# A change to a kernel

A Trainium2 kernel in raw Bass. Each change is traced through the code before it is run; then its result is given, and at the end why.

## The inputs

The reference program's inputs, by name, type and shape:

~~~text
L0_attn_x: float32 [4, 512, 128]
L0_attn_W_in: float32 [128, 128]
L0_attn_b_in: float32 [128]
L0_attn_log_A: float32 [128]
L0_attn_B_vec: float32 [128]
L0_attn_C: float32 [128, 128]
L0_attn_D: float32 [128]
L0_ffn_w_gate: float32 [352, 128]
L0_ffn_w_up: float32 [352, 128]
L0_ffn_w_down: float32 [128, 352]
L1_attn_Wq: float32 [128, 1024]
L1_attn_Wk: float32 [128, 1024]
L1_attn_Wv: float32 [128, 1024]
L1_attn_pre_proj: float32 [16, 16]
L1_attn_post_proj: float32 [16, 16]
L1_attn_mem_k: float32 [16, 16, 64]
L1_attn_mem_v: float32 [16, 16, 64]
L1_attn_Wo: float32 [1024, 128]
L1_attn_bo: float32 [128]
L1_ffn_w12: float32 [8, 256, 128]
L1_ffn_w3: float32 [8, 128, 128]
L1_ffn_shared_w1: float32 [512, 128]
L1_ffn_shared_w2: float32 [512, 128]
L1_ffn_shared_w3: float32 [128, 512]
L1_ffn_router_w: float32 [8, 128]
L1_ffn_expert_bias: float32 [8]
~~~

## The kernel

This version passes the check below. Parts that the changes do not touch are left out, as marked.

~~~python
import concourse.bass as bass
from concourse import mybir
from contextlib import ExitStack
F32 = mybir.dt.float32
I32 = mybir.dt.int32
BF16 = mybir.dt.bfloat16
ALU = mybir.AluOpType
ACT = mybir.ActivationFunctionType
AX = mybir.AxisListType
P = 128
B, T, D = 4, 512, 128
TT = T // P
FI, QB = 352, 16
FCH = [(0, 128), (128, 128), (256, 96)]
H, DH, MEM, TOPK = 16, 64, 16, 64
# ... lines 16 to 19 left out
NE, RH, SH = 8, 128, 4
UNITS = NE + SH
W = MEM + T
NT = [MEM + P * (t + 1) for t in range(TT)]
OFF = [sum(NT[:t]) for t in range(TT)]
STOT = sum(NT)
HEADS = B * H
TURNS = [(t, jt) for jt in range(TT) for t in range(jt, TT)]
DOWN = 2.0 ** -64
HIDDEN = -2.0 ** -4
LOW = -3e38
# ... lines 31 to 37 left out
SAMPLE = (48, 128)
# ... lines 39 to 51 left out
def mixed_layers_kernel(nc, xT, W_in, b_in, log_A, B_vec, Cm, Dv, w_gate, w_up, w_down, WqT, WkT, WvT,
                        pre, post, memkT, memvT, Wo, bo, w12T, w3T, s1T, s2T, s3T, rwT, ebias, steer, outT):
    ctx = ExitStack()
    with ctx:
        def sb(name, shape, dt=F32):
            return ctx.enter_context(nc.sbuf_tensor(name, shape, dt))
# ... lines 58 to 60 left out
        def sem(name):
            if name not in names:
                names[name] = ctx.enter_context(nc.semaphore(name))
            return names[name]
# ... lines 65 to 68 left out
        causal = sb("causal", [P, W])
        earlier = sb("earlier", [P, NE, NE])
        onehot = sb("onehot", [3 * NE, NE, P], BF16)
# ... lines 72 to 78 stand in the diff
        wd_raw = sb("wd_raw", [P, FI])
        guT = sb("guT", [P, 2, FI])
        wdT = sb("wdT", [P, 3, D])
# ... lines 82 to 86 left out
        mk_s = sb("mk_s", [P, C, MEM])
        mv_s = sb("mv_s", [P, C, MEM])
        mixed = sb("mixed", [P, 2 * PAIRS])
        turned_heads = [mixed[:, PAIRS * i:PAIRS * i + PAIRS] for i in range(2)]
        per_head = [sb(f"per_head{i}", [P, H, HD]) for i in range(2)]
        AT, G = per_head[0][:, :, 0:D], per_head[0][:, :, D:HD]
        Bw, UmT = per_head[1][:, :, 0:D], per_head[1][:, :, D:HD]
        um_turned = sb("um_turned", [P, H, MEM])
        heads_store = [nc.dram_tensor(f"heads_store{i}", [P, H * HD], F32, kind="Internal").ap() for i in range(2)]
        mixed_store = [nc.dram_tensor(f"mixed_store{i}", [P, PAIRS], F32, kind="Internal").ap() for i in range(2)]
        Um = sb("Um", [P, 2, D])
        w12_s = sb("w12_s", [P, NE, 2 * RH])
        w3_s = sb("w3_s", [P, NE, D])
# ... lines 100 to 102 left out
        rw_s = sb("rw_s", [P, NE])
        eb_s = sb("eb_s", [P, NE])
        xr = sb("xr", [P, B, T])
        xn = sb("xn", [P, B, T])
# ... lines 107 to 113 stand in the diff
        hqT = turned[:, 0:6, :].rearrange("p (a k) n -> p a k n", a=2)
        diag = turned[:, 0:B, :]
        diag3 = [turned[:, i, :] for i in (6, 0, 1, 2)]
        Y = [sb(f"Y{i}", [P, W]) for i in range(2)]
        U_st = [turned[:, 3 + i, :].rearrange("p (t d) -> p t d", t=TT) for i in range(2)]
# ... lines 119 to 127 stand in the diff
        def tiles_of(flat):
            return [flat[:, OFF[t]:OFF[t] + NT[t]] for t in range(TT)]
        y = [tiles_of(mixed_flat[:, STOT * i:STOT * i + STOT]) for i in range(2)]
        near = tiles_of(mixed_flat[:, 2 * STOT:3 * STOT])
        steer_s = sb("steer_s", [P, 12, TT])
        size = [sb(f"size{i}", [P, TT]) for i in range(2)]
# ... lines 134 to 145 stand in the diff
        odd2 = sb("odd2", [P, 2 * WIN])
        top = sb("top", [P, TT, WIN])
        further = sb("further", [P, TT, WIN])
        pick = sb("pick", [P, TT, 2 * WIN])
        vk_far = sb("vk_far", [P, TT])
        picked_top = sb("picked_top", [P, TT, WIN])
        vk = sb("vk", [P, TT])
        yk = sb("yk", [P, TT])
# ... lines 154 to 160 stand in the diff
        score = sb("score", [P, RT, NE])
# ... lines 162 to 168 stand in the diff
        gT = [x[0:3 * NE, 0:T] for x in unread]
        mo_s = Ex[0][:, 0:2, 0:T]
        mo_h = Ex[1][:, 0:2, 0:T]
        bA = pb("bA", 512)
# ... lines 173 to 178 left out
        scores_in = [bA[:, 0:NT[0]], bA[:, OFF[1]:OFF[1] + NT[1]], bBC[:, 0:NT[2]], bBC[:, 512 - MEM:1024]]
        hits_in = bA[0:1, 512 - 2 * TT * WIN:512].rearrange("p (t k) -> p t k", t=TT)
        steer_p = bA[:, OFF[2]:OFF[2] + TT]
        vk_p = bA[:, OFF[2] + TT:OFF[2] + 2 * TT]
# ... lines 183 to 187 left out
        mm = nc.tensor.matmul
        loads = {
# ... lines 190 to 197 left out
            "w_mix": [(spread_heads[i][H * k:H * k + H, H * k:H * k + H], w) for i, w in enumerate((pre, post)) for k in range(PART)],
# ... lines 199 to 203 left out
        def _(sp):
# ... lines 205 to 229 left out
            for b in range(B):
                sp.wait_ge(sem("out_ready"), b + 1)
                sp.dma_start(outT[b, :, :], xc[:, b, :]).then_inc(sem("stored"), 16)
            sp.wait_ge(sem("stored"), 16 * B)
        @block.tensor
        def _(pe):
# ... lines 236 to 268 left out
            def means(q, sequences):
                for b in sequences:
# ... lines 271 to 274 left out
                    mm(quad[b], mean_w[:, :], xr[:, b, :], start=True, stop=True).then_inc(sem("ln_mean"), 1)
            def deviations(q):
# ... lines 277 to 281 left out
                for b in range(B):
                    pe.wait_ge(sem("ln_diag"), B * q + b + 1)
                    mm(quad[b], ones_w[:, :], diag[:, b, :], start=True, stop=True).then_inc(sem("ln_wide"), 1)
# ... lines 285 to 288 left out
            for b in range(B):
                pe.wait_ge(sem("ln_out"), b + 1)
                mm(quad[b], win_s[:, :], xn[:, b, :], start=True, stop=True).then_inc(sem("u_done"), 1)
# ... lines 292 to 294 left out
            for b in range(B):
                pe.wait_ge(sem("scan_done"), b + 1)
                if b == 3:
                    pe.wait_ge(sem("res_ready"), 1)
                mm(octo[4 + b % 3], c_s[:, :], xc[:, b, :], start=True, stop=True).then_inc(sem("y_ssm"), 1)
# ... lines 300 to 316 left out
            def gate_up(b, tiles):
                pe.wait_ge(sem("xqT_copied"), b + 1)
                for t in tiles:
# ... lines 320 to 323 left out
                    mm(quad[2 + i % 2][:, 0:FI], sq[:, b, t * P:t * P + P], guT[:, 1, :], start=True, stop=True).then_inc(sem("gu_done"), 1)
            for b in range(B):
# ... lines 326 to 331 left out
                for t in range(TT):
                    last = nc.tensor.transpose(octo[4 + b % 3][:, t * P:t * P + P], xc[:, b, t * P:t * P + P], ident[:, :])
# ... lines 334 to 336 left out
            def mean3(b):
                pe.wait_ge(sem("res_ready"), B + b + 1)
                mm(ln3_bank[b], mean_w[:, :], xr[:, b, :], start=True, stop=True).then_inc(sem("ln_mean"), 1)
            def var3(b):
                pe.wait_ge(sem("ln_sq"), 2 * B + b + 1)
                for t in range(TT):
                    last = mm(ln3_bank[b][:, t:t + 1], sq[:, b, t * P:t * P + P], mean_w[:, 0:1], start=True, stop=True)
                last.then_inc(sem("ln_var"), 1)
            def wide3(b):
                pe.wait_ge(sem("ln_diag"), 2 * B + b + 1)
                mm(ln3_bank[b], ones_w[:, :], diag3[b], start=True, stop=True).then_inc(sem("ln_wide"), 1)
            def down(b):
# ... lines 349 to 352 left out
                for k, (o, n) in enumerate(FCH):
                    for t in range(TT):
                        last = nc.tensor.transpose(banks[k][0:n, t * P:t * P + P], h_tok[b][:, t, o:o + n], ident[:, :])
                    last.then_inc(sem("hqT_done"), 1)
                pe.wait_ge(sem("hqT_copied"), 3 * b + 3)
                for k, (o, n) in enumerate(FCH):
                    last = mm(out[:, :], wdT[0:n, k, :], hqT[0:n, b % 2, k, :], start=k == 0, stop=k == 2)
# ... lines 360 to 394 stand in the diff
                    a = MEM + jt * P
                    last = mm(bFGI[:, k * P:k * P + P], Ex[g % 2][:, t, a:a + P], spread[:, t, :], start=True, stop=True)
                last.then_inc(sem("turned_all"), 1)
            def values(g):
                b, h = divmod(g, H)
                u = U_st[g % 2]
                pe.wait_ge(sem("u_copied"), g + 1)
# ... lines 402 to 405 left out
                for jt in range(TT):
                    n = T - jt * P
                    last = mm(bH[:, jt * P:T], u[:, jt, :], PT[:, at:at + n], start=h + jt == 0, stop=False)
                    at += n
                last.then_inc(sem("pv_done"), 1)
            def found(g):
                pe.wait_ge(sem("pick_ready"), g + 1)
                mm(hits_in, ones_w[:, 0:1], pick[:, :, :], start=True, stop=True).then_inc(sem("hits_ready"), 1)
            def turn_memory(b):
                pe.wait_ge(sem("mem_ready"), H * (b + 1))
                pe.wait_ge(sem("pt_copied"), H * (b + 1))
                for i in range(2):
                    for t in range(TT):
                        last = nc.tensor.transpose(bFGI[:, i * T + t * P:i * T + t * P + P], mem_w[:, t, 8 * i:8 * i + 8, :], ident[:, :])
                last.then_inc(sem("memT_done"), 1)
            def memory_values(b):
                pe.wait_ge(sem("memT_copied"), b + 1)
                for i in range(2):
                    last = mm(bH[:, :], Um[:, i, :], memT[:, i, :], start=False, stop=i == 1)
# ... lines 425 to 427 left out
            for b in range(B):
# ... lines 429 to 438 left out
                if b == B - 1:
                    pe.wait_ge(sem("h_tok_done"), TT * B)
                    mix(1)
                    pe.wait_ge(sem("mix_copied"), 11)
                    pe.wait_ge(sem("mix_back0"), 16 * PART)
# ... lines 444 to 450 stand in the diff
                    pe.wait_ge(sem("mix_copied"), 10)
                    mean3(0)
            mean3(1)
            mean3(2)
            def mean4(b):
                pe.wait_ge(sem("sum_taken"), b + 1)
                mm(ln4_bank[b], mean_w[:, :], xr[:, b, :], start=True, stop=True).then_inc(sem("ln_mean"), 1)
            def var4(b):
                pe.wait_ge(sem("ln_sq"), 3 * B + b + 1)
                for t in range(TT):
                    last = mm(ln4_bank[b][:, t:t + 1], sq[:, b, t * P:t * P + P], mean_w[:, 0:1], start=True, stop=True)
                last.then_inc(sem("ln_var"), 1)
            def wide4(b):
                pe.wait_ge(sem("ln_diag"), 3 * B + b + 1)
                mm(ln4_bank[b], ones_w[:, :], diag4[b], start=True, stop=True).then_inc(sem("ln_wide"), 1)
            def route(b):
                pe.wait_ge(sem("ln_out"), 3 * B + b + 1)
                for t in range(TT):
                    last = mm(bE[:, (TT * b + t) * NE:(TT * b + t + 1) * NE], xn[:, b, t * P:t * P + P], rw_s[:, :], start=True, stop=True)
                last.then_inc(sem("route_done"), 1)
            def turn_gates(b):
# ... lines 472 to 474 left out
                for t in range(TT):
                    last = mm(octo[4][0:3 * NE, t * P:t * P + P], gates[:, TT * b + t, :], ident_h[:, :], start=True, stop=True)
                last.then_inc(sem("gT_done"), 1)
            def up(i):
# ... lines 479 to 482 left out
                if u >= SH:
# ... lines 484 to 487 left out
                    mm(octo[4 + i % 2], onehot[:, e, :], gT[b % 2][:, :], start=True, stop=True)
                else:
                    w1, w2 = s1_s[:, u * P:u * P + P], s2_s[:, u * P:u * P + P]
                mm(half_bank[i % 2][0], w1, xn[:, b, :], start=True, stop=True)
                mm(half_bank[i % 2][1], w2, xn[:, b, :], start=True, stop=True).then_inc(sem("mo_up"), 1)
            def down4(i):
                b, u = unit(i)
                if u == 0 and b >= 2:
                    pe.wait_ge(sem("out_ready"), b - 1)
                pe.wait_ge(sem("mo_ready"), i + 1)
# ... lines 498 to 504 stand in the diff
                    turn_weights(g - 1)
                if g == HEADS:
                    wide4(0)
                    wide4(1)
# ... lines 509 to 527 stand in the diff
                        wide3(b)
# ... lines 529 to 535 stand in the diff
                    mean4(0)
                    mean4(1)
                if g == HEADS - 1:
# ... lines 539 to 560 left out
        def _(act):
            cp = ACT.Copy
            jobs = enumerate(mix_jobs())
            def head_copies(i):
# ... lines 565 to 568 left out
                for half in range(2):
                    act.wait_ge(sem(f"heads_done{half}"), 3 * i + 3)
                    nc.scalar.activation(per_head[i][:, half:H:2, D:HD], octo[4 + 2 * half][:, 0:C * MEM].rearrange("p (h m) -> p h m", h=C), cp).then_inc(sem("heads_copied"), 1)
# ... lines 572 to 582 left out
            def squares(q, sequences):
                for b in sequences:
                    act.wait_ge(sem("ln_xc"), B * q + b + 1)
                    nc.scalar.activation(sq[:, b, :], xc[:, b, :], ACT.Square).then_inc(sem("ln_sq"), 1)
# ... lines 587 to 599 left out
            nc.scalar.activation(negA[:, :], vecs[:, 1:2], ACT.Exp).then_inc(sem("expA"), 1)
            act.wait_ge(sem("bB_ready"), 1)
            for b in range(B):
                act.wait_ge(sem("u_done"), b + 1)
                nc.scalar.activation(sq[:, b, :], quad[b], ACT.Identity, scale=vecs[:, 2:3], bias=bB[:, :]).then_inc(sem("scan_in_ready"), 1)
# ... lines 605 to 608 left out
            for b in range(B):
                act.wait_ge(sem("xt_done"), b + 1)
                nc.scalar.activation(xc[:, b, :], quad[b], cp).then_inc(sem("x_tok_ready"), 1)
            act.wait_ge(sem("w4_turned"), 1)
            for i in range(2):
                nc.scalar.activation(guT[:, i, :], quad[i][:, 0:FI], cp)
# ... lines 615 to 618 left out
            def silus(b, tiles):
                for i in (TT * b + t for t in tiles):
                    act.wait_ge(sem("gu_done"), i + 1)
                    nc.scalar.activation(hsilu[:, i % 2, :], quad[i % 2][:, 0:FI], ACT.Silu).then_inc(sem("hsilu_ready"), 1)
            for b in range(B):
# ... lines 624 to 626 left out
                nc.scalar.activation(sq[:, b, :], octo[4 + b % 3], cp).then_inc(sem("xqT_copied"), 1)
# ... lines 628 to 634 left out
            def key_copy(g):
                act.wait_ge(sem("y_done"), g + 1)
                if g >= 2:
                    act.wait_ge(sem("s_done"), 3 * (g - 1))
                nc.scalar.activation(Y[g % 2][:, MEM:W], bE[:, :], cp).then_inc(sem("y_copied"), 1)
            def first_tally(g):
# ... lines 641 to 659 stand in the diff
                if g >= 2:
                    act.wait_ge(sem("turned_all"), g - 1)
# ... lines 662 to 669 stand in the diff
                    act.wait_ge(sem("pv_done"), g)
                nc.scalar.activation(PT, bFGI[:, 0:P * len(TURNS)], cp).then_inc(sem("pt_copied"), 1)
            def value_copy(g):
                act.wait_ge(sem("projected"), g + 1)
                if g >= 2:
                    act.wait_ge(sem("pv_done"), g - 1)
                nc.scalar.activation(U_st[g % 2], bE[:, :].rearrange("p (t d) -> p t d", t=TT), cp).then_inc(sem("u_copied"), 1)
            def memory_copies(b):
                act.wait_ge(sem("memT_done"), b + 1)
                nc.scalar.activation(memT, bFGI[:, 0:2 * T].rearrange("p (i n) -> p i n", i=2), cp).then_inc(sem("memT_copied"), 1)
            mix_copy(1)
            silus(1, (0, 1))
            for b in range(B):
# ... lines 683 to 692 left out
                if b == B - 1:
                    mix_copy(1)
                    key_copy(0)
                hidden_copies(b)
            def roots(first, end):
# ... lines 698 to 729 stand in the diff
                if g == HEADS - 1:
                    roots(0, 2)
            roots(2, 3)
            for i in range(B * UNITS):
# ... lines 734 to 738 left out
                if b % 2 and u == SH - 1:
                    for k in (b - 1, b):
                        act.wait_ge(sem("gT_done"), k + 1)
                        nc.scalar.activation(gT[k % 2][:, :], octo[4][0:3 * NE, :], cp).then_inc(sem("gT_copied"), 1)
# ... lines 743 to 746 left out
                if i == 5:
                    act.wait_ge(sem("route_done"), B)
                    nc.scalar.activation(score[:, :, :], bE[:, 0:RT * NE].rearrange("p (t e) -> p t e", t=RT), ACT.Sigmoid).then_inc(sem("score_ready"), 1)
        @block.vector
        def _(dve):
# ... lines 752 to 788 left out
            V.memset(least[:, :], LEAST)
            V.memset(ones_w[:, :], 1.0).then_inc(sem("const_ready"), 1)
            def centre(q, sequences):
                for b in sequences:
                    dve.wait_ge(sem("ln_mean"), B * q + b + 1)
                    V.tensor_tensor(xc[:, b, :], xr[:, b, :], quad[b], ALU.subtract).then_inc(sem("ln_xc"), 1)
            def deviation(q, b, bank):
                r = rstd[:, TT * b:TT * b + TT]
                dve.wait_ge(sem("ln_var"), B * q + b + 1)
                V.tensor_scalar(r, bank[:, 0:TT], EPS, None, ALU.add)
                dve.drain()
                V.reciprocal(r, r).then_inc(sem("ln_inv"), 1)
            def normed(q, b, bank):
                dve.wait_ge(sem("ln_wide"), B * q + b + 1)
                V.tensor_tensor(xn[:, b, :], xc[:, b, :], bank, ALU.mult).then_inc(sem("ln_out"), 1)
            def scale(q):
# ... lines 805 to 809 left out
            scale(0)
            dve.wait_ge(sem("w_small"), LOADED["w_small"])
            V.tensor_tensor(bB[:, :], vecs[:, 0:1], vecs[:, 2:3], ALU.mult).then_inc(sem("bB_ready"), 1)
# ... lines 813 to 823 stand in the diff
                dve.wait_ge(sem("y_ssm"), b + 1)
                V.tensor_tensor(xr[:, b, :], xr[:, b, :], octo[4 + b % 3], ALU.add).then_inc(sem("res_ready"), 1)
# ... lines 826 to 841 left out
            quantise(wd_raw[:, :], FI).then_inc(sem("wq4_ready"), 1)
            dve.drain()
            def centre4(b):
                dve.wait_ge(sem("ln_mean"), 3 * B + b + 1)
                V.tensor_tensor(xc[:, b, :], xr[:, b, :], ln4_bank[b], ALU.subtract).then_inc(sem("ln_xc"), 1)
            def hidden(b, tiles):
                for t in tiles:
                    i = TT * b + t
                    dve.wait_ge(sem("hsilu_ready"), i + 1)
                    V.tensor_tensor(h_tok[b][:, t, :], hsilu[:, i % 2, :], quad[2 + i % 2][:, 0:FI], ALU.mult).then_inc(sem("h_tok_done"), 1)
            for b in range(B):
# ... lines 853 to 856 left out
                quant_step(xc[:, b, :], T)
                if b == 3:
                    hidden(0, (2, 3))
                quant_round(xc[:, b, :], T).then_inc(sem("xq_ready"), 1)
                dve.drain()
            def down_add(b):
                dve.wait_ge(sem("down_done"), b + 1)
                V.tensor_tensor(xr[:, b, :], xr[:, b, :], (bE if b < B - 1 else bH)[:, :], ALU.add).then_inc(sem("res_ready"), 1)
            def centre3(b):
                dve.wait_ge(sem("ln_mean"), 2 * B + b + 1)
                V.tensor_tensor(xc[:, b, :], xr[:, b, :], ln3_bank[b], ALU.subtract).then_inc(sem("ln_xc"), 1)
            for b in range(B):
                h_all, n_all = h_tok[b].rearrange("p t f -> p (t f)"), TT * FI
# ... lines 870 to 883 left out
                    deviation(2, 0, ln3_bank[0])
                quant_round(h_all, n_all).then_inc(sem("hq_ready"), 1)
# ... lines 886 to 916 stand in the diff
                V.tensor_scalar(flips[:, :], away[:, :].bitcast(I32), REST, TWO, ALU.bitwise_or, ALU.bitwise_xor).then_inc(sem("flips_ready"), 1)
                dve.wait_ge(sem("flips_ready"), g + 1)
                for t in (3, 2, 1, 0):
                    dve.wait_ge(sem("y_ready"), TT * g + 4 - t)
# ... lines 921 to 926 left out
            def read_hits(g):
                dve.wait_ge(sem("hits_ready"), g + 1)
                with nc.allow_low_precision(reason="whole numbers up to 512"):
                    V.tensor_reduce(hits[:, TT:TT + 1], hits_in[:, :, 0:WIN], AX.XY, ALU.add).then_inc(sem("hits_added"), 1)
                    V.tensor_reduce(hits[:, 0:TT], hits_in, AX.X, ALU.add).then_inc(sem("hits_read"), 1)
            def redo_missed(g):
                dve.wait_ge(sem("hits_added"), g + 1)
                dve.wait_ge(sem("hits_read"), g + 1)
                with dve.If(dve.value_load(hits[0:1, TT:TT + 1]) < TT * P):
                    for t in range(TT):
                        V.match_replace(near[t], top[:, t, :], near[t], LOW)
                    with nc.allow_low_precision(reason="whole numbers up to 512"):
                        V.tensor_reduce(hits[:, TT + 1:TT + 2], hits[:, 0:TT], AX.X, ALU.add)
# ... lines 940 to 943 left out
                    V.tensor_tensor(further[:, :, :], pick[:, :, WIN:2 * WIN], further[:, :, :], ALU.mult)
# ... lines 945 to 953 left out
                    with dve.If(dve.value_load(hits[0:1, TT + 1:TT + 2]) < TT * P):
# ... lines 955 to 958 left out
                        with dve.Fori(0, TOPK // WIN):
                            for t in range(TT):
                                with dve.If(per_tile[t] < P):
# ... lines 962 to 964 left out
                                    V.match_replace(near[t], top_all[:, :], near[t], LOW)
                                    dve.drain()
            def keep(g):
                for t in range(TT):
                    dve.wait_ge(sem("exp_done"), TT * g + t + 1)
                    V.scalar_tensor_tensor(Ex[g % 2][:, t, 0:NT[t]], y[g % 2][t], yk[:, t:t + 1], Ex[g % 2][:, t, 0:NT[t]],
                                           ALU.is_ge, ALU.mult, accum_out=rsum[:, t:t + 1]).then_inc(sem("kept"), 1)
                dve.wait_ge(sem("kept"), TT * (g + 1))
                V.reciprocal(rinv[g % 2][:, :], rsum[:, :]).then_inc(sem("p_ready"), 1)
            def take_sum(b):
                dve.wait_ge(sem("att_done"), b + 1)
                V.scalar_tensor_tensor(xr[:, b, :], bH[:, :], vecs[:, 4:5], xr[:, b, :], ALU.add, ALU.add).then_inc(sem("sum_taken"), 1)
            def pick_tops(g):
                dve.wait_ge(sem("pick_ready"), g + 1)
                dve.wait_ge(sem("topped"), 2 * g + 2)
                V.tensor_tensor(picked_top[:, :, :], pick[:, :, 0:WIN], top[:, :, :], ALU.mult).then_inc(sem("top_picked"), 1)
            def add_tops(g):
                dve.wait_ge(sem("top_picked"), g + 1)
                V.tensor_reduce(vk_p, picked_top[:, :, :], AX.X, ALU.add).then_inc(sem("vk_ready"), 1)
# ... lines 984 to 991 stand in the diff
                if there:
                    flip(g)
                    nearest(g, (3, 2))
                    nearest(g, (1, 0))
                    if g == 0:
                        for b in range(1, B):
# ... lines 998 to 1021 stand in the diff
                if there:
# ... lines 1023 to 1030 stand in the diff
                if g == HEADS - 2:
                    centre4(0)
                    centre4(1)
                if g == HEADS - 1:
                    deviation(3, 0, ln4_bank[0])
                    deviation(3, 1, ln4_bank[1])
            def route(b):
                rows = slice(TT * b, TT * b + TT)
                V.tensor_tensor(sbias[:, rows, :], score[:, rows, :], eb_s[:, :].unsqueeze(1).broadcast_to((P, TT, NE)), ALU.add)
                dve.drain()
                other = sbias[:, rows, :].unsqueeze(2).broadcast_to((P, TT, NE, NE))
                mine = sbias[:, rows, :].unsqueeze(3).broadcast_to((P, TT, NE, NE))
# ... lines 1043 to 1045 left out
                V.tensor_tensor(cmpe, cmpe, earlier[:, :, :].unsqueeze(1).broadcast_to((P, TT, NE, NE)), ALU.mult)
                dve.drain()
                V.tensor_tensor(cmpg, cmpg, cmpe, ALU.add)
                dve.drain()
                V.tensor_reduce(rank[:, :, :], cmpg, AX.X, ALU.add)
            def weigh_experts(b):
                rows = slice(TT * b, TT * b + TT)
                V.scalar_tensor_tensor(gate[:, :, :], rank[:, :, :], 2.0, score[:, rows, :], ALU.is_lt, ALU.mult)
                dve.drain()
                high, middle, low = (gates[:, rows, NE * i:NE * i + NE] for i in range(3))
# ... lines 1056 to 1062 left out
            def add_out(b):
                dve.wait_ge(sem("mo_down"), last_unit(b) + 1)
                V.tensor_tensor(xc[:, b, :], xr[:, b, :], octo[6 + b % 2], ALU.add).then_inc(sem("out_ready"), 1)
# ... lines 1066 to 1101 left out
        def _(pool):
            Gp = nc.gpsimd
            for w in spread_heads:
                last = Gp.memset(w[:, :], 0.0)
            last.then_inc(sem("heads_zeroed"), 1)
            Gp.memset(ident[:, :], 0.0)
            Gp.memset(causal[:, :], 0.0)
            Gp.memset(earlier[:, :, :], 1.0)
            Gp.memset(onehot[:, :, :], 0.0)
            pool.drain()
            Gp.affine_select(out=ident[:, :], in_=ident[:, :], compare_op=ALU.not_equal, fill=1.0, base=0,
                             pattern=[[-1, P]], channel_multiplier=1).then_inc(sem("ident_ready"), 1)
            Gp.affine_select(out=causal[:, W - P:W], in_=causal[:, W - P:W], compare_op=ALU.is_ge, fill=HIDDEN / DOWN, base=0,
                             pattern=[[-1, P]], channel_multiplier=1)
            Gp.affine_select(out=earlier[:, :, :], in_=earlier[:, :, :], compare_op=ALU.is_gt, fill=0.0, base=0,
                             pattern=[[1, NE], [-1, NE]], channel_multiplier=0)
            for i in range(3):
                Gp.affine_select(out=onehot[:, :, :], in_=onehot[:, :, :], compare_op=ALU.not_equal, fill=1.0, base=-NE * i,
                                 pattern=[[-1, NE], [0, P]], channel_multiplier=1)
                pool.drain()
            Gp.tensor_copy(ident_h[:, :], ident[:, :])
# ... lines 1123 to 1125 left out
            Gp.tensor_copy(um_turned[:, :, :], UmT).then_inc(sem("um_gathered"), 1)
            def stage_memory_keys(g):
                if g >= 2:
                    pool.wait_ge(sem("s_done"), 3 * (g - 1))
                Gp.tensor_copy(Y[g % 2][:, 0:MEM], G[:, g % H, :]).then_inc(sem("g_staged"), 1)
# ... lines 1131 to 1141 stand in the diff
                pool.wait_ge(sem("tallied0_last"), g + 1)
                Gp.tensor_tensor(moved[:, :], above[:, :], cf[ph][:, 2, :], ALU.mult)
                pool.drain()
                Gp.tensor_tensor(nthr[ph][0][:, :], moved[:, :], cf[ph][:, 1, :], ALU.add).then_inc(sem("nthr1_ready"), 1)
                pool.drain()
                Gp.tensor_tensor(cf[ph][:, 4, :], nthr[ph][0][:, :], cf[ph][:, 4, :], ALU.add)
            def third_threshold(g):
                ph = g % 2
                pool.wait_ge(sem("tallied"), g + 1)
                Gp.tensor_tensor(moved[:, :], signs[:, :], cf[ph][:, 3, :], ALU.mult)
                pool.drain()
                Gp.tensor_tensor(nthr[ph][1][:, :], moved[:, :], cf[ph][:, 4, :], ALU.add)
                pool.drain().then_inc(sem("nthr2_ready"), 1)
            def shift(g):
                ph = g % 2
# ... lines 1157 to 1163 stand in the diff
                pool.drain()
                Gp.tensor_tensor(pick[:, :, :], odd2[:, :].unsqueeze(1).broadcast_to((P, TT, 2 * WIN)),
                                 away2[:, :].unsqueeze(2).broadcast_to((P, TT, 2 * WIN)), ALU.subtract)
                pool.drain()
                Gp.tensor_scalar(pick[:, :, :], pick[:, :, :], 0.0, None, ALU.is_equal).then_inc(sem("pick_ready"), 1)
            def spread_scale(g):
                b, h = divmod(g, H)
# ... lines 1171 to 1174 left out
                Gp.tensor_tensor(spread[:, :, :], ident[:, :].unsqueeze(1).broadcast_to((P, TT, P)),
                                 r[:, :].unsqueeze(2).broadcast_to((P, TT, P)), ALU.mult).then_inc(sem("spread_ready"), 1)
            def weigh_memory(g):
                b, h = divmod(g, H)
                r = rinv[g % 2]
# ... lines 1180 to 1204 stand in the diff
            for b in range(B):
                pool.wait_ge(sem("ln_root"), max(b, 1) + 1)
                Gp.tensor_tensor(diag4[b].rearrange("p (t n) -> p t n", t=TT), ident[:, :].unsqueeze(1).broadcast_to((P, TT, P)),
                                 rstd[:, TT * b:TT * b + TT].unsqueeze(2).broadcast_to((P, TT, P)), ALU.mult).then_inc(sem("ln_diag"), 1)
def steering(ph):
# ... lines 1210 to 1212 left out
    for t in range(TT):
        for p in range(P):
            n = MEM + P * t + p + 1
            sigma = sqrt(pi / 2) / SAMPLE[min(t, 1)]
            out[p, 5, t] = NT[t] - 2 * min(n, TOPK) + 1
            if n <= TOPK:
                hidden = -HIDDEN * (SAMPLE[0] - 1 - p)
# ... lines 1220 to 1229 left out
            if t < first_on_vector(ph):
                out[p, 0:3, t] = z * sigma, AIM * step - z * sigma, -step
            else:
                out[p, 0:3, t] = -z * sigma, (AIM - NT[t] / 2) * step - z * sigma, -step / 2
# ... lines 1234 to 1268 left out
~~~

## The check

Each version is built for the chip and then run in the instruction-level simulator with its race detector on. The run must end, and the outputs must be finite and agree with the reference within bounds. A version can fail by a data race, a semaphore race, a deadlock, NaN or inf, wrong values, a read of memory that it has not written, or a refusal by the build. The simulator fills memory that was never written with NaN and refuses most reads of bytes that still belong to an earlier tile.

## Change 1, to the kernel above

~~~diff
--- before.py
+++ after.py
@@ -72,7 +72,8 @@
         win_s = sb("win_s", [P, D])
         c_s = sb("c_s", [P, D])
         vecs = sb("vecs", [P, 5])
-        decay = sb("decay", [P, T])
+        spread = sb("spread", [P, TT, P])
+        decay = spread[:, :, :].rearrange("p t n -> p (t n)")
         bB = sb("bB", [P, 1])
         negA = sb("negA", [P, 1])
         wg_raw = sb("wg_raw", [P, 2, 3, D])
@@ -107,7 +108,6 @@
         xc = sb("xc", [P, B, T])
         sq = sb("sq", [P, B, T])
         rstd = sb("rstd", [P, B * TT])
-        hsilu = sb("hsilu", [P, 2, FI])
         qmax = sb("qmax", [P, TT * FI // QB])
         qrec = sb("qrec", [P, TT * FI // QB])
         turned = sb("turned", [P, 7, T])
@@ -119,9 +119,10 @@
         PT = turned[:, 0:3, :].rearrange("p i n -> p (i n)")[:, 0:P * len(TURNS)]
         mem_w = sb("mem_w", [P, TT, H, MEM])
         memT = turned[:, 5:7, :]
-        Sx = [sb(f"Sx{i}", [P, TT, W]) for i in range(2)]
+        Sx = [sb(f"Sx{i}", [P, TT, W]) for i in range(3)]
+        hsilu = Sx[2][:, :, :].rearrange("p t n -> p (t n)")[:, 0:2 * FI].rearrange("p (i f) -> p i f", i=2)
         Ex = [sb(f"Ex{i}", [P, TT, W]) for i in range(2)]
-        h_tok = [x[:, :, :].rearrange("p t n -> p (t n)")[:, 0:TT * FI].rearrange("p (t f) -> p t f", t=TT) for x in Sx + Ex]
+        h_tok = [x[:, :, :].rearrange("p t n -> p (t n)")[:, 0:TT * FI].rearrange("p (t f) -> p t f", t=TT) for x in Sx[0:2] + Ex]
         work = sb("work", [P, TT, W])
         qe = work[:, :, :].rearrange("p t n -> p (t n)")[:, 0:TT * FI]
         mixed_flat = mixed[:, :]
@@ -134,12 +135,12 @@
         cf = [sb(f"cf{i}", [P, 5, TT]) for i in range(2)]
         moved = sb("moved", [P, TT])
         nthr = [[sb(f"nthr{i}_{k}", [P, TT]) for k in range(2)] for i in range(2)]
-        spread = sb("spread", [P, TT, P])
         above = sb("above", [P, TT])
         signs = sb("signs", [P, TT])
         least = sb("least", [P, 1])
         over = [sb(f"over{i}", [P, TT]) for i in range(2)]
-        unread = [sb(f"unread{i}", [P, STOT], BF16) for i in range(3)]
+        unread = [sb(f"unread{i}", [P, STOT], BF16) for i in range(2)]
+        unread_last = work[:, :, :].rearrange("p t n -> p (t n)")[:, 0:STOT]
         away = sb("away", [P, TT])
         away2 = sb("away2", [P, TT])
         flips = sb("flips", [P, TT], I32)
@@ -154,7 +155,7 @@
         hits = sb("hits", [1, 2 + TT], I32)
         top_all = sb("top_all", [P, 8])
         rmax = [sb(f"rmax{i}", [P, TT]) for i in range(2)]
-        nmax = [sb(f"nmax{i}", [P, TT]) for i in range(2)]
+        nmax = [sb(f"nmax{i}", [P, TT]) for i in range(3)]
         rsum = sb("rsum", [P, TT])
         rinv = [sb(f"rinv{i}", [P, TT]) for i in range(2)]
         RT = B * TT
@@ -162,7 +163,7 @@
         sbias = sb("sbias", [P, RT, NE])
         cmpg = Sx[0][:, :, :].rearrange("p t n -> p (t n)")[:, 0:TT * NE * NE].rearrange("p (t a c) -> p t a c", t=TT, a=NE)
         cmpe = Sx[1][:, :, :].rearrange("p t n -> p (t n)")[:, 0:TT * NE * NE].rearrange("p (t a c) -> p t a c", t=TT, a=NE)
-        diag4 = [x[:, :, :].rearrange("p t n -> p (t n)")[:, TT * NE * NE + k * T:TT * NE * NE + k * T + T] for x in Sx for k in range(2)]
+        diag4 = [x[:, :, :].rearrange("p t n -> p (t n)")[:, TT * NE * NE + k * T:TT * NE * NE + k * T + T] for x in Sx[0:2] for k in range(2)]
         rank = sb("rank", [P, TT, NE])
         gate = sb("gate", [P, TT, NE])
         gates = sb("gates", [P, RT, 3 * NE], BF16)
@@ -360,35 +361,35 @@
                 last.then_inc(sem("down_done"), 1)
             def keys(g):
                 b, h = divmod(g, H)
-                if g >= 4:
-                    pe.wait_ge(sem("u_copied"), g - 3)
+                if g >= 5:
+                    pe.wait_ge(sem("u_copied"), g - 4)
                 elif g:
                     pe.wait_ge(sem("y_copied"), g)
                 mm(bE[:, :], AT[:, h, :], xn[:, b, :], start=True, stop=True).then_inc(sem("y_done"), 1)
             def projected(g):
                 b, h = divmod(g, H)
-                pe.wait_ge(sem("y_copied"), min(g + 4, HEADS))
+                pe.wait_ge(sem("y_copied"), min(g + 5, HEADS))
                 for jt in range(TT):
                     done = mm(bE[:, jt * P:jt * P + P], xn[:, b, jt * P:jt * P + P], Bw[:, h, :], start=True, stop=True)
                 done.then_inc(sem("projected"), 1)
-            def scores(g):
+            def scores_wide(g):
                 b, h = divmod(g, H)
                 k = Y[g % 2]
                 pe.wait_ge(sem("g_staged"), g + 1)
                 pe.wait_ge(sem("y_copied"), g + 1)
                 if g:
                     pe.wait_ge(sem("fetched"), TT * (g - 1) + 2)
-                for t in range(TT):
-                    x_t = xn[:, b, t * P:t * P + P]
-                    if t == 2 and g:
-                        pe.wait_ge(sem("fetched"), TT * g)
-                    if t < 3:
-                        last = mm(scores_in[t], x_t, k[:, 0:NT[t]], start=True, stop=True)
-                    else:
-                        mm(scores_in[3][:, 0:MEM], x_t, k[:, 0:MEM], start=True, stop=True).then_inc(sem("s_done"), 1)
-                        last = mm(scores_in[3][:, MEM:W], x_t, k[:, MEM:W], start=True, stop=True)
-                    if t in (1, 3):
-                        last.then_inc(sem("s_done"), 1)
+                mm(scores_in[2], xn[:, b, 2 * P:3 * P], k[:, 0:NT[2]], start=True, stop=True)
+                mm(scores_in[3][:, 0:MEM], xn[:, b, 3 * P:4 * P], k[:, 0:MEM], start=True, stop=True).then_inc(sem("s_done"), 1)
+                mm(scores_in[3][:, MEM:W], xn[:, b, 3 * P:4 * P], k[:, MEM:W], start=True, stop=True).then_inc(sem("s_done"), 1)
+            def scores_narrow(g):
+                b, h = divmod(g, H)
+                k = Y[g % 2]
+                if g:
+                    pe.wait_ge(sem("fetched"), TT * g)
+                for t in range(2):
+                    last = mm(scores_in[t], xn[:, b, t * P:t * P + P], k[:, 0:NT[t]], start=True, stop=True)
+                last.then_inc(sem("s_done"), 1)
             def turn_weights(g):
                 pe.wait_ge(sem("spread_ready"), g + 1)
                 for k, (t, jt) in enumerate(TURNS):
@@ -444,7 +445,8 @@
                     pe.wait_ge(sem("ln_out"), 2 * B + 1)
                     pe.wait_ge(sem("res_ready"), B + b)
                     keys(0)
-                    scores(0)
+                    scores_wide(0)
+                    scores_narrow(0)
                     keys(1)
                 down(b)
                 if b == 1:
@@ -498,7 +500,7 @@
                 w = s3_s[:, u, :] if u < SH else w3_s[:, u - SH, :]
                 last = mm(octo[6 + b % 2], w, mo_h[:, i % 2, :], start=u == 0, stop=u == UNITS - 1)
                 last.then_inc(sem("mo_down"), 1)
-            for g in range(-2, HEADS + 1):
+            for g in range(-3, HEADS + 1):
                 if g == 1:
                     pe.wait_ge(sem("ln_out"), 3 * B)
                 if 0 <= g - 1:
@@ -509,19 +511,21 @@
                     pe.wait_ge(sem("yk_ready"), HEADS)
                     mean4(2)
                 if 0 <= g < HEADS:
+                    projected(g)
                     found(g)
-                    projected(g)
+                if 0 <= g + 4 < HEADS:
+                    scores_wide(g + 4)
                 if 0 <= g - 1:
                     values(g - 1)
-                if g and g % H == 0:
+                if g > 0 and g % H == 0:
                     turn_memory(g // H - 1)
-                if 0 <= g + 3 < HEADS:
-                    scores(g + 3)
-                if g + 4 < HEADS:
-                    keys(g + 4)
+                if 0 <= g + 4 < HEADS:
+                    scores_narrow(g + 4)
+                if g + 5 < HEADS:
+                    keys(g + 5)
+                if g == -3:
+                    mean3(3)
                 if g == -2:
-                    mean3(3)
-                if g == -1:
                     for b in range(1, B):
                         var3(b)
                     for b in range(1, B):
@@ -529,7 +533,7 @@
                 if g == HEADS:
                     var4(2)
                     up(0)
-                if g and g % H == 0:
+                if g > 0 and g % H == 0:
                     memory_values(g // H - 1)
                 if g == HEADS - 2:
                     pe.wait_ge(sem("fetched"), TT * HEADS)
@@ -641,19 +645,19 @@
                 act.wait_ge(sem("fetched"), TT * (g + 1))
                 act.wait_ge(sem("thr0_ready"), g + 1)
                 for t in range(first_on_vector(g), TT):
-                    last = nc.scalar.activation(unread[1][:, OFF[t]:OFF[t] + NT[t]], Sx[g % 2][:, t, 0:NT[t]], ACT.Sign, bias=cf[g % 2][:, 0, t:t + 1],
+                    last = nc.scalar.activation(unread[1][:, OFF[t]:OFF[t] + NT[t]], Sx[g % 3][:, t, 0:NT[t]], ACT.Sign, bias=cf[g % 2][:, 0, t:t + 1],
                                                 accum_out=above[:, t:t + 1])
                 last.then_inc(sem("tallied0_last"), 1)
             def tally(g):
                 act.wait_ge(sem("nthr1_ready"), g + 1)
                 for t in range(TT):
-                    last = nc.scalar.activation(unread[0][:, OFF[t]:OFF[t] + NT[t]], Sx[g % 2][:, t, 0:NT[t]], ACT.Sign, bias=nthr[g % 2][0][:, t:t + 1],
+                    last = nc.scalar.activation(unread[0][:, OFF[t]:OFF[t] + NT[t]], Sx[g % 3][:, t, 0:NT[t]], ACT.Sign, bias=nthr[g % 2][0][:, t:t + 1],
                                                 accum_out=signs[:, t:t + 1])
                 last.then_inc(sem("tallied"), 1)
             def count(g):
                 for t in (3, 2, 1, 0):
                     act.wait_ge(sem("y_ready"), TT * g + 4 - t)
-                    last = nc.scalar.activation(unread[2][:, OFF[t]:OFF[t] + NT[t]], y[g % 2][t], ACT.Sign, bias=least[:, :],
+                    last = nc.scalar.activation(unread_last[:, OFF[t]:OFF[t] + NT[t]], y[g % 2][t], ACT.Sign, bias=least[:, :],
                                                 accum_out=over[g % 2][:, t:t + 1])
                 last.then_inc(sem("counted"), 1)
             def weigh(g):
@@ -662,8 +666,8 @@
                     act.wait_ge(sem("mem_ready"), g - 1)
                 act.wait_ge(sem("nmax_ready"), g + 1)
                 for t in range(TT):
-                    nc.scalar.activation(Ex[g % 2][:, t, 0:NT[t]], Sx[g % 2][:, t, 0:NT[t]], ACT.Exp,
-                                         bias=nmax[g % 2][:, t:t + 1], scale=1 / DOWN).then_inc(sem("exp_done"), 1)
+                    nc.scalar.activation(Ex[g % 2][:, t, 0:NT[t]], Sx[g % 3][:, t, 0:NT[t]], ACT.Exp,
+                                         bias=nmax[g % 3][:, t:t + 1], scale=1 / DOWN).then_inc(sem("exp_done"), 1)
             def turned_copy(g):
                 act.wait_ge(sem("turned_all"), g + 1)
                 if g:
@@ -698,32 +702,30 @@
                 act.wait_ge(sem("ln_inv"), 3 * B + end)
                 rows = rstd[:, TT * first:TT * end]
                 nc.scalar.activation(rows, rows, ACT.Sqrt).then_inc(sem("ln_root"), 1)
-            for g in range(-2, HEADS + 1):
-                if g == -1:
-                    tally(0)
-                if g + 3 < HEADS:
-                    key_copy(g + 3)
-                if 0 < g + 1 < HEADS:
-                    tally(g + 1)
-                if g == -1:
+            for g in range(-3, HEADS + 1):
+                if g + 4 < HEADS:
+                    key_copy(g + 4)
+                if 0 <= g + 1 < HEADS:
+                    count(g + 1)
+                if 0 <= g < HEADS:
+                    value_copy(g)
+                if 0 <= g - 1:
+                    turned_copy(g - 1)
+                if 0 <= g + 2 < HEADS:
+                    tally(g + 2)
+                if g == -2:
                     squares(2, (B - 1,))
                     act.wait_ge(sem("ln_inv"), 3 * B)
                     nc.scalar.activation(rstd[:, TT:], rstd[:, TT:], ACT.Sqrt).then_inc(sem("ln_root"), 1)
-                if 0 <= g - 1:
-                    turned_copy(g - 1)
                 if g == HEADS:
                     squares(3, (2,))
                 if 0 <= g + 1 < HEADS:
                     weigh(g + 1)
-                if 0 <= g < HEADS:
-                    value_copy(g)
                 if g > 0 and g % H == 0:
                     memory_copies(g // H - 1)
-                if 0 <= g + 1 < HEADS:
-                    count(g + 1)
-                if 0 <= g + 2 < HEADS:
-                    first_tally(g + 2)
-                if g == -2:
+                if 0 <= g + 3 < HEADS:
+                    first_tally(g + 3)
+                if g == -3:
                     squares(2, (1, 2))
                 if g == HEADS - 2:
                     squares(3, (0, 1))
@@ -813,11 +815,11 @@
             dve.wait_ge(sem("expA"), 1)
             V.tensor_scalar(negA[:, :], negA[:, :], -1.0, None, ALU.mult)
             dve.drain()
-            V.tensor_copy(decay[:, :], negA[:, :].broadcast_to((P, T)))
+            V.tensor_copy(decay, negA[:, :].broadcast_to((P, T)))
             dve.drain()
             for b in range(B):
                 dve.wait_ge(sem("scan_in_ready"), b + 1)
-                V.tensor_tensor_scan(xc[:, b, :], decay[:, :], sq[:, b, :], 0.0, ALU.mult, ALU.add).then_inc(sem("scan_done"), 1)
+                V.tensor_tensor_scan(xc[:, b, :], decay, sq[:, b, :], 0.0, ALU.mult, ALU.add).then_inc(sem("scan_done"), 1)
                 V.scalar_tensor_tensor(xr[:, b, :], xn[:, b, :], vecs[:, 3:4], xr[:, b, :], ALU.mult, ALU.add)
             dve.drain()
             for b in range(B):
@@ -886,31 +888,31 @@
             dve.wait_ge(sem("w_moe"), LOADED["w_moe"])
             dve.wait_ge(sem("masks_ready"), 1)
             def free_for_fetch(g):
-                if g >= 2:
-                    dve.wait_ge(sem("exp_done"), TT * (g - 1))
-                    dve.wait_ge(sem("counted"), g - 1)
+                if g >= 3:
+                    dve.wait_ge(sem("exp_done"), TT * (g - 2))
+                    dve.wait_ge(sem("counted"), g - 2)
             def fetch(g, tiles):
                 for t in tiles:
                     if t != 1:
-                        dve.wait_ge(sem("s_done"), 3 * g + (1, 0, 2, 3)[t])
-                    V.tensor_tensor_reduce(out=Sx[g % 2][:, t, 0:NT[t]], in0=scores_in[t], in1=causal[:, W - NT[t]:W], scale=DOWN, scalar=LOW,
+                        dve.wait_ge(sem("s_done"), 3 * g + (3, 0, 1, 2)[t])
+                    V.tensor_tensor_reduce(out=Sx[g % 3][:, t, 0:NT[t]], in0=scores_in[t], in1=causal[:, W - NT[t]:W], scale=DOWN, scalar=LOW,
                                            op0=ALU.add, op1=ALU.max, accum_out=rmax[g % 2][:, t:t + 1]).then_inc(sem("fetched"), 1)
             def measure_first(g):
-                dve.wait_ge(sem("fetched"), TT * g + 1)
-                V.tensor_reduce(size[g % 2][:, 0:1], Sx[g % 2][:, 0, MEM:MEM + SAMPLE[0]], AX.X, ALU.add, apply_absolute_value=True)
+                dve.wait_ge(sem("fetched"), TT * g + 3)
+                V.tensor_reduce(size[g % 2][:, 0:1], Sx[g % 3][:, 0, MEM:MEM + SAMPLE[0]], AX.X, ALU.add, apply_absolute_value=True)
             def measure_others(g):
                 dve.wait_ge(sem("fetched"), TT * g + 4)
-                V.tensor_reduce(size[g % 2][:, 1:TT], Sx[g % 2][:, 1:TT, MEM:MEM + SAMPLE[1]], AX.X, ALU.add,
+                V.tensor_reduce(size[g % 2][:, 1:TT], Sx[g % 3][:, 1:TT, MEM:MEM + SAMPLE[1]], AX.X, ALU.add,
                                 apply_absolute_value=True).then_inc(sem("sized"), 1)
             def tally(g):
                 dve.wait_ge(sem("thr0_ready"), g + 1)
                 for t in range(first_on_vector(g)):
-                    last = V.tensor_scalar(unread[1][:, OFF[t]:OFF[t] + NT[t]], Sx[g % 2][:, t, 0:NT[t]], cf[g % 2][:, 0, t:t + 1], 0.0, ALU.is_ge, ALU.add,
+                    last = V.tensor_scalar(unread[1][:, OFF[t]:OFF[t] + NT[t]], Sx[g % 3][:, t, 0:NT[t]], cf[g % 2][:, 0, t:t + 1], 0.0, ALU.is_ge, ALU.add,
                                            accum_out=above[:, t:t + 1])
                 last.then_inc(sem("tallied0"), 1)
             def flip(g):
-                if g + 2 < HEADS:
-                    dve.wait_ge(sem("s_done"), 3 * (g + 2) + 1)
+                if g + 3 < HEADS:
+                    dve.wait_ge(sem("s_done"), 3 * (g + 3) + 3)
                 dve.wait_ge(sem("counted"), g + 1)
                 V.tensor_tensor(away[:, :], over[g % 2][:, :], steer_p, ALU.add).then_inc(sem("away_ready"), 1)
                 dve.wait_ge(sem("away_ready"), g + 1)
@@ -984,8 +986,8 @@
             def last_kept(g):
                 dve.wait_ge(sem("vk_ready"), g + 1)
                 V.tensor_tensor(yk[:, :].bitcast(I32), vk_p.bitcast(I32), flips[:, :], ALU.bitwise_xor).then_inc(sem("yk_ready"), 1)
-            for g in range(-2, HEADS):
-                there, coming = 0 <= g, g + 2 < HEADS
+            for g in range(-3, HEADS):
+                there, coming = 0 <= g, g + 3 < HEADS
                 if g == 0:
                     V.tensor_copy(steer_p, steer_s[:, 5, :]).then_inc(sem("steer_moved"), 1)
                     dve.wait_ge(sem("steer_moved"), 1)
@@ -998,24 +1000,26 @@
                             normed(2, b, ln3_bank[b])
                     if g > H and g % H == 1:
                         take_sum(g // H - 1)
+                if coming:
+                    free_for_fetch(g + 3)
+                    fetch(g + 3, (2, 3))
+                if there:
                     read_hits(g)
                     pick_tops(g)
                     add_tops(g)
                 if coming:
-                    free_for_fetch(g + 2)
-                    fetch(g + 2, (0,))
+                    fetch(g + 3, (0,))
                 if there:
                     last_kept(g)
                 if coming:
-                    fetch(g + 2, (1, 2))
-                    measure_first(g + 2)
-                    fetch(g + 2, (3,))
+                    fetch(g + 3, (1,))
+                    measure_first(g + 3)
                 if there:
                     dve.wait_ge(sem("yk_ready"), g + 1)
                     redo_missed(g)
                 if coming:
-                    measure_others(g + 2)
-                if g == -1:
+                    measure_others(g + 3)
+                if g == -2:
                     centre3(B - 1)
                     for b in range(1, B):
                         deviation(2, b, ln3_bank[b])
@@ -1023,8 +1027,8 @@
                     dve.wait_ge(sem("yk_ready"), g + 1)
                     keep(g)
                 if coming:
-                    tally(g + 2)
-                if g == -2:
+                    tally(g + 3)
+                if g == -3:
                     down_add(B - 1)
                     centre3(1)
                     centre3(2)
@@ -1131,11 +1135,11 @@
             def first_threshold(g):
                 ph = g % 2
                 pool.wait_ge(sem("sized"), g + 1)
-                if g >= 2:
-                    pool.wait_ge(sem("counted"), g - 1)
+                if g >= 3:
+                    pool.wait_ge(sem("counted"), g - 2)
                 Gp.tensor_tensor(cf[ph][:, :, :], size[ph][:, :].unsqueeze(1).broadcast_to((P, 5, TT)), steer_s[:, 6 * ph:6 * ph + 5, :],
                                  ALU.mult).then_inc(sem("thr0_ready"), 1)
-                Gp.tensor_scalar(nmax[ph][:, :], rmax[ph][:, :], -1 / DOWN, None, ALU.mult).then_inc(sem("nmax_ready"), 1)
+                Gp.tensor_scalar(nmax[g % 3][:, :], rmax[ph][:, :], -1 / DOWN, None, ALU.mult).then_inc(sem("nmax_ready"), 1)
             def second_threshold(g):
                 ph = g % 2
                 pool.wait_ge(sem("tallied0"), g + 1)
@@ -1157,7 +1161,7 @@
                 if g >= 2:
                     pool.wait_ge(sem("kept"), TT * (g - 1))
                 for t in (3, 2, 1, 0):
-                    Gp.tensor_tensor(y[ph][t], Sx[ph][:, t, 0:NT[t]], nthr[ph][1][:, t:t + 1].broadcast_to((P, NT[t])), ALU.add).then_inc(sem("y_ready"), 1)
+                    Gp.tensor_tensor(y[ph][t], Sx[g % 3][:, t, 0:NT[t]], nthr[ph][1][:, t:t + 1].broadcast_to((P, NT[t])), ALU.add).then_inc(sem("y_ready"), 1)
             def pick_last(g):
                 pool.wait_ge(sem("away_ready"), g + 1)
                 Gp.tensor_tensor(away2[:, :], away[:, :], away[:, :], ALU.mult)
@@ -1180,25 +1184,26 @@
                 if h == 0 and b:
                     pool.wait_ge(sem("memT_done"), b)
                 Gp.tensor_tensor(mem_w[:, :, h, :], Ex[g % 2][:, :, 0:MEM], r[:, :].unsqueeze(2).broadcast_to((P, TT, MEM)), ALU.mult).then_inc(sem("mem_ready"), 1)
-            for g in range(-3, HEADS):
+            for g in range(-4, HEADS):
                 if 0 <= g + 1 < HEADS:
-                    second_threshold(g + 1)
+                    shift(g + 1)
+                if g >= 0:
+                    pick_last(g)
+                if 0 <= g + 2 < HEADS:
+                    second_threshold(g + 2)
                 if g >= 1:
                     weigh_memory(g - 1)
-                if g >= 0:
-                    pick_last(g)
-                if g + 3 < HEADS:
-                    stage_memory_keys(g + 3)
-                if 0 <= g + 1 < HEADS:
-                    third_threshold(g + 1)
-                    shift(g + 1)
-                if 0 <= g + 2 < HEADS:
-                    first_threshold(g + 2)
-                if g == -1:
+                if g + 4 < HEADS:
+                    stage_memory_keys(g + 4)
+                if 0 <= g + 3 < HEADS:
+                    first_threshold(g + 3)
+                if g == -2:
                     pool.wait_ge(sem("ln_root"), 1)
                     for b in range(1, B):
                         Gp.tensor_tensor(diag3[b].rearrange("p (t n) -> p t n", t=TT), ident[:, :].unsqueeze(1).broadcast_to((P, TT, P)),
                                          rstd[:, TT * b:TT * b + TT].unsqueeze(2).broadcast_to((P, TT, P)), ALU.mult).then_inc(sem("ln_diag"), 1)
+                if 0 <= g + 2 < HEADS:
+                    third_threshold(g + 2)
                 if g >= 0:
                     spread_scale(g)
             weigh_memory(HEADS - 1)
~~~

### Trace

1. The diff, hunk by hunk.
 - `spread` moves up and `decay` becomes a view of it.
 - `hsilu` becomes a view of a third `Sx` buffer; `h_tok` and `diag4` keep the first two.
 - `unread` drops to two buffers, and `unread_last` is a view of `work`. `nmax` gets three slots.
 - PE: `keys` runs one head further ahead, and `projected` waits for `y_copied` up to g+5. `scores` splits into `scores_wide` (bBC, two `s_done`) and `scores_narrow` (bA, third `s_done`). The loop starts at -3, and `mean3(3)`, `var3`, `wide3` move to -3/-2.
 - ACT: reads `Sx[g % 3]`, `nmax[g % 3]`; order is now key_copy(g+4), count(g+1), value_copy(g), turned_copy(g-1), tally(g+2), weigh(g+1), first_tally(g+3).
 - DVE: fetches g+3 in order 2, 3, 0, 1; `flip` waits for `3 * (g + 3) + 3`; the LN3 block moves from -1 to -2.
 - Pool: the loop starts at -4 and `shift` leads.

2. Space. Added: 4·528·4 = 8448 bytes and one `nmax` of 16. Removed: `hsilu` 2816, `decay` 2048, one `unread` 1344·2 = 2688. Net growth is 912 bytes per partition. The full total cannot be formed because declarations are left out.

3. Aliases. `decay` is read only by the scans on DVE; `spread` is first written by `spread_scale(0)`, which comes after head 0's `keep` on DVE. `hsilu` lies in `Sx[2]`, first overwritten by fetch(2) on DVE, after DVE's own `hidden` reads. `unread_last` holds 1344 of 2112 fp32 elements; count(0) needs `y_ready`, long after the quantising. Later users of `work` in left-out lines are not visible. `gT[b % 2]` needs two `unread` buffers and has two.

4. Is a third `Sx` slot released correctly? fetch(g+3) waits `exp_done >= TT*(g+1)`, so weigh(g) is over, and `counted >= g+1`, so count(g) is over, which waited on all `y_ready` of shift(g). For fetch(3): exp_done 4, counted 1. For fetch(63): exp_done 244, counted 61. Those cover the readers of slot g%3.

5. `nmax[g%3]`: first_threshold(g+3) waits `counted >= g+1`, but count(g) now precedes weigh(g) on ACT. Is weigh(g) still reading the slot? The Pool also waits `sized >= g+4`, and measure_others(g+3) follows the `exp_done` wait in `free_for_fetch(g+3)`. That closes it.

6. Two-slot `rmax`, `size`, `cf`, `nthr`. fetch(g+3) overwrites `rmax` of head g+1. DVE has passed `thr0_ready >= g+3` in tally(g+2); the Pool issued that after the nmax operation of g+1 with drains between. `cf` of g+1 was last read in third_threshold(g+1), one Pool trip before first_threshold(g+3). `above` is rewritten only after `thr0_ready` of the next head, which follows second_threshold. `signs` is rewritten only after `nthr1_ready` of the next head, which follows third_threshold. All are ordered.

7. `y[ph]` and `over`: shift(g+1) waits `kept >= TT*g`, so keep(g-1) is over, and with it flip(g-1) and count(g-1).

8. Deadlock test, middle trip g. Pool shift(g+1) needs DVE trip g-1. pick_last(g) needs flip(g), which needs count(g) of ACT trip g-1 and scores(g+3) of PE trip g-1. second_threshold(g+2) needs tallies of trips g-1. PE projected(g) needs `y_copied` g+5, the first ACT job of trip g, whose `y_done` came from keys(g+4) in PE trip g-1. ACT tally(g+2) follows second_threshold, and weigh(g+1) needs `mem_ready` g, before which Pool needs no later ACT job. No cycle. At -2, var3 needs squares after tally(0), whose threshold came from trip -3 tallies; diag3 stands after first_threshold(1). No cycle there either.

9. bBC and bE. scores_wide(g) waits `fetched` 4(g-1)+2, which now means tiles 2 and 3. fetch tile 2 waits `s_done` +1, when bank 0 of bBC is finished. keys(5) at trip 0 waits `u_copied` 1. These banks hold.

10. bA is shared by `scores_in[0]` (0:144), `scores_in[1]` (144:416), `steer_p` (416:420), `vk_p` (420:424) and `hits_in` (448:512). The Trainium skill's PSUM page says a TensorE write and a VectorE access in one bank and quadrant collide even at disjoint columns, so every pair must be ordered. In steady state: found(g) comes after flip(g)'s `away_ready`; DVE then fetches only tiles 2 and 3 in bBC, and waits `hits_ready`. scores_narrow(g+4) waits `fetched` 4(g+4), after `last_kept`. The next `flip` waits 3(g+4)+3. Sound for g >= 0.

11. One bA access remains: at DVE g == 0, `V.tensor_copy(steer_p, steer_s[:, 5, :])` runs before flip(0) and its wait. Which PE write to bA can be live? PE trip -1 issues scores_narrow(3), after `fetched >= 12`. DVE meets 12 at the end of fetch(2) in its trip -1, then runs measure_first(2), measure_others(2), tally(2), and the copy. Their waits: own `fetched`, and `thr0_ready >= 3`.

12. Does `thr0_ready` 3 imply scores_narrow(3)? Pool trip -1: shift(0), second_threshold(1), stage_memory_keys(3) with `s_done >= 6`, first_threshold(2). It learns of scores(1), not of `s_done` 12. DVE itself knows only `s_done` 9 from fetch(2). flip(0) would wait 12, but stands behind the copy.

13. What ordered this before? Old DVE trip -1 ran `deviation(2, b, ...)`, waiting `ln_var` from var3, which PE issued in trip -1 after scores(2), the last bA write before found(0). Now var3 sits in PE trip -2, after scores_narrow(2) but before scores_narrow(3). The LN3 wait no longer covers it.

14. Can it overlap in time? PE scores_wide(3) needs `g_staged` 4, produced directly before first_threshold(2), and behind the four adds of shift(0). PE then has three wide matmuls before the narrow ones, while DVE has only tally(2) between `thr0_ready` and the copy. Overlap is plausible, and no semaphore excludes it. The columns are disjoint, so it is a bank conflict and not an overwrite.

15. Tail. `diag4` uses `Sx[0]` and `Sx[1]`; head 63 is in `Sx[0]`, and roots(0,2) follows weigh(63) on ACT. Sound.

16. Weighing: slot rotation and waits of the deepened pipeline hold. The one fault is the start-up write of `steer_p` into bA, unordered with scores_narrow(3). The forecast is a data race of the PSUM bank kind, subject to the detector counting disjoint columns of a bank as a conflict.

Verdict before the run: it fails with a data race (chance of passing: 27 in 100).

### Result

The version failed with a data race.

~~~text
PsumBankConflict: PSUM bank conflict (core 0): DVE WRITE(bA) and the earlier PE WRITE(bA) both use PSUM bank 0, partitions 0-31, and nothing orders them: the earlier instruction is PE instruction #313 and engine DVE is only synchronized with PE instructions through #305.
Prior Instruction I-601 :  PE Matmult out=[dt.float32@bA_set+144:[[512, 128], [1, 272]]] in=[dt.float32@Y1_set:[[528, 128], [1, 272]], dt.float32@xn_set+128:[[2048, 128], [1, 128]]] start_tensor_calc=True stop_tensor_calc=True tile_size=(128, 128) tile_position=(0, 0)  update:S[s_done]++1
Current Instruction I-6219 : DVE TensorCopy out=[dt.float32@bA_set+416:[[512, 128], [1, 4]]] in=[dt.float32@steer_s_set+20:[[48, 128], [1, 4]]]  update:S[steer_moved]++1
~~~

## Trying a fix

Steps 11 to 14 found it: I-601 is `scores_narrow(3)` writing bA+144, PE #313; DVE's `steer_p` copy I-6219 writes bA+416, knowing PE only through #305. Waiting at the copy is cheapest. Likewise, `projected(63)` may have lost its order behind `value_copy(62)` on bE.

~~~diff
--- before.py
+++ after.py
@@ -370,4 +370,6 @@
                 b, h = divmod(g, H)
                 pe.wait_ge(sem("y_copied"), min(g + 5, HEADS))
+                if g:
+                    pe.wait_ge(sem("u_copied"), g)
                 for jt in range(TT):
                     done = mm(bE[:, jt * P:jt * P + P], xn[:, b, jt * P:jt * P + P], Bw[:, h, :], start=True, stop=True)
@@ -990,4 +992,5 @@
                 there, coming = 0 <= g, g + 3 < HEADS
                 if g == 0:
+                    dve.wait_ge(sem("s_done"), 12)
                     V.tensor_copy(steer_p, steer_s[:, 5, :]).then_inc(sem("steer_moved"), 1)
                     dve.wait_ge(sem("steer_moved"), 1)
~~~

Count 12 is the last increment of `scores_narrow(3)`, which needs nothing behind the copy; `flip(0)` waits for it anyway. At head 63 neither `keys` nor `tally` orders the bE write, and `count(63)` now precedes `value_copy(62)`; `u_copied` >= 63 does. That copy needs only earlier PE work, so no cycle arises. No space is added. Users of `work`, banks and waits in left-out lines remain the main risk. Chance of passing: 77 in 100.

The patched version passed the check.

The pass confirms that waiting for `s_done` 12 ends the reported conflict; the patched version was not run on a chip. The `u_copied` wait on bE was not tested alone. That its order was "lost" rests on reading; left-out lines of `spread_scale` may matter, so it may be order beyond need. Printed code shows no overlap given up before head 63. "Needs only earlier PE work" is false: on ACT `value_copy(62)` stands behind `count(63)`, hence behind the Pool's `shift(63)`. No printed wait of that chain needs `projected(63)`, so the absence of a cycle stands.

## Why change 1 failed

The skill's PSUM page decides: two engines in one bank and quadrant must be ordered, disjoint columns included. Before the change `var3` followed `scores(2)`, the last `bA` write before `found(0)`, so `ln_var` protected the copy. If the accesses overlapped, a chip would raise `PSUM_COLLISION`, and the page has colliding VectorE writes mostly dropped, so `steer_p` could be wrong; not run.

The trace in hindsight. Steps 11 to 13 decided it, and they hold. The sums hold too: 8448 + 16 - 2816 - 2048 - 2688 = 912, and `fetch(63)` waits `exp_done` 244 and `counted` 61. Step 3 on `spread` rests partly on the left-out wait lines of `spread_scale`, and it leaves later users of `work` open. Step 14's closeness in time is an estimate that the message does not measure. The result settles step 16's doubt: the checker counts disjoint columns of one bank as a conflict. The patched version's pass, with two waits added, agrees in the simulator with the rotation, space and deadlock checks of steps 2 to 8; it does not show whether the bE wait was needed. Step 9's "These banks hold" goes too far for bE: it checks `keys(5)` only, and no printed line orders `projected(63)` after `value_copy(62)`. Step 16's "The one fault" therefore rests on the left-out lines as well.

To carry over. When a pipeline is deepened and start-up work moves to another trip, list every one-time access to a shared PSUM bank before the loop's first guarded use. For each, find the wait that covers the newest access, read or write, by any other engine to that bank and quadrant, since an unrelated wait may have been giving that order.
